# A change to a kernel

A Trainium2 kernel in raw Bass. Each change is traced through the code before it is run; then its result is given, and at the end why.

## The inputs

From the reference program:

~~~python
kernel_name = 'mk_early_fusion_embed_d1_tok_img768_r4_56ce98'
~~~

The reference program's inputs, by name, type and shape:

~~~text
x: float32 [8, 3, 96, 96]
x_txt: int32 [8, 128]
mask_BS_i1_0: int32 [8, 128]
L0_tok_conv_w: float32 [192, 3, 16, 16]
L0_tok_conv_b: float32 [192]
L0_tok_pos_table: float32 [1024, 192]
L0_txt_emb_word: float32 [8000, 192]
L0_txt_emb_pos: float32 [1024, 192]
L0_txt_emb_ln_s: float32 [192]
L0_txt_emb_ln_b: float32 [192]
L0_txt_Wq: float32 [4, 192, 192]
L0_txt_bq: float32 [4, 192]
L0_txt_Wk: float32 [4, 192, 192]
L0_txt_bk: float32 [4, 192]
L0_txt_Wv: float32 [4, 192, 192]
L0_txt_bv: float32 [4, 192]
L0_txt_Wo: float32 [4, 192, 192]
L0_txt_bo: float32 [4, 192]
L0_txt_ln1_s: float32 [4, 192]
L0_txt_ln1_b: float32 [4, 192]
L0_txt_W1: float32 [4, 192, 768]
L0_txt_b1: float32 [4, 768]
L0_txt_W2: float32 [4, 768, 192]
L0_txt_b2: float32 [4, 192]
L0_txt_ln2_s: float32 [4, 192]
L0_txt_ln2_b: float32 [4, 192]
L0_attn_w_q: float32 [192, 192]
L0_attn_w_k: float32 [192, 192]
L0_attn_w_v: float32 [192, 192]
L0_attn_w_o: float32 [192, 192]
L0_attn_b_o: float32 [192]
L0_ffn_in_weight: float32 [768, 192]
L0_ffn_in_bias: float32 [768]
L0_ffn_out_weight: float32 [768, 192]
~~~

## The kernel

This version passes the check below. Parts that the changes do not touch are left out, as marked.

~~~python
from contextlib import ExitStack
import numpy as np
import concourse.bass as bass
from concourse import mybir
F32 = mybir.dt.float32
F32R = mybir.dt.float32r
I32 = mybir.dt.int32
U32 = mybir.dt.uint32
ALU = mybir.AluOpType
ACT = mybir.ActivationFunctionType
AX_X = mybir.AxisListType.X
B, T, D, H, HD, L, FF = 8, 128, 192, 12, 16, 4, 768
IMG_SIDE, PATCH, CH = 96, 16, 3
NI = (IMG_SIDE // PATCH) ** 2
N = NI + T
NH = N // 2
# ... lines 17 to 25 left out
PAIRS = B // 2
STEPS = L * PAIRS
W = 64
# ... lines 29 to 31 left out
MASKED = -1e30
PADKEYS = W
# ... lines 34 to 38 left out
JR, JC = 3, 6
JT = 8
def program(nc, a_, out):
    ctx = ExitStack()
    with ctx:
        def sb(name, shape, dt=F32):
            return ctx.enter_context(nc.sbuf_tensor(name, shape, dt))
        def sem(name):
            return ctx.enter_context(nc.semaphore(name))
        def sems(name, n):
            return [sem(f"{name}{i}") for i in range(n)]
# ... lines 50 to 69 left out
        ids = sb("ids", [T, B], I32)
        ids_low = sb("ids_low", [T, B], I32)
        ids_up = sb("ids_up", [T, B], I32)
        rows = sb("rows", [T, B], I32)
        emb_pos = sb("emb_pos", [T, D])
        emb_ln = sb("emb_ln", [T, 2, D])
        e_stats = sb("e_stats", [T, B, 6])
        e_mv = sb("e_mv", [T, B, 2])
        e_var = sb("e_var", [T, B])
        e_rstd = sb("e_rstd", [T, B])
        mask0 = sb("mask0", [128, B, T])
        mask = sb("mask", [128, STEPS, 2, T])
# ... lines 82 to 84 left out
        hid = sb("hid", [128, STEPS + PAIRS, 2, D])
# ... lines 86 to 88 left out
        words = borrowed(4, B * D).rearrange("p (b d) -> p b d", b=B)
        patches = borrowed(8, PC * IT * IP).rearrange("p (c t) -> p c t", c=PC)
        conv_w = borrowed(13, PC * D).rearrange("p (c d) -> p c d", c=PC)
        key_mask = borrowed(16, B * T).bitcast(I32).rearrange("p (b t) -> p b t", b=B)
# ... lines 93 to 130 left out
        jpT = mask[:].rearrange("p s u t -> p (s u t)")[0:NH, 0:2 * H * N].rearrange("p (k h t) -> p k h t", k=2, h=H)
# ... lines 132 to 135 left out
        jaT = sb("jaT", [KD + 1, KT, PT])
        jz = sb("jz", [128, 3, D])
        jst = sb("jst", [128, 3, 6])
        jmv = sb("jmv", [128, 3, 2])
        jve = sb("jve", [128, 3])
        jrs = sb("jrs", [128, 3])
        jn = sb("jn", [128, 3, D])
        jx1T = sb("jx1T", [KD + 1, KT, PT])
        jf = sb("jf", [128, FC, PT])
        jout = sb("jout", [128, 3, D])
        TILES = ((0, 128, 0), (1, 128, T + IP), (2, IP, T))
        banks_s = ctx.enter_context(nc.psum_tensor("banks_s", [128, 4, 512], F32))
        banks_m = ctx.enter_context(nc.psum_tensor("banks_m", [128, 4, 512], F32))
        bank = [banks_s[:, i, :] for i in range(4)] + [banks_m[:, i, :] for i in range(4)]
        TXT = bank[4:8]
        def score_bank(i):
            return bank[(0, 1, 2, 3, 2, 3)[i]]
        def turned_bank(i):
            return bank[i % 2]
        weighed = banks_m[:, 2:4, :].rearrange("p b c -> p (b c)")
        IMG_AT = (0, 3)
        def up_at(y, c):
            return TXT[2] if c == 2 and isinstance(y, int) and y == STEPS - 1 else TXT[(3, 1, 0)[c]]
        def down_at(y):
            return TXT[2] if isinstance(y, int) and y >= STEPS - 2 else TXT[0]
        UP_IN = (5, 6, 7, 4)
        def words_in(q):
            return bank[7][:, 0:2 * D]
        def image_in(q):
            return bank[4 if q == 1 else 6][0:IP, 0:D]
        LAST = PAIRS - 1
        GROUPS = ((slice(0, T), TILES[0:1]), (slice(T, PT), TILES[1:3]))
        LAST_UP = (((6, 0, 4), (7, 4, 2)), ((3, 0, 2), (0, 2, 2), (5, 4, 2)))
        s_ids, s_embtab, s_mask, s_conv = (sem(f"s_{n}_loaded") for n in ("ids", "embtab", "mask", "conv"))
        s_jw = sem("s_joint_weights_loaded")
        s_words = sems("s_words_loaded", PAIRS)
        dma_w = {n: sem(f"s_dma_{n}") for n in ("wqk", "wv", "wo", "ln1", "w1", "w2", "ln2")}
        ok_w = {n: sem(f"s_ok_{n}") for n in ("wqk", "wv", "wo", "ln1", "w1", "w2", "ln2")}
        s_sel = sem("s_head_selectors")
        s_ident, s_vset, s_pset = sem("s_ident"), sem("s_vector_constants"), sem("s_pool_constants")
        s_ids_step, s_rows = sem("s_ids_step"), sem("s_rows_ready")
        s_e = sems("s_embedding_step", 4)
        s_img_ps = sems("s_img_psum", 2)
        s_evar, s_erstd = sem("s_evar"), sem("s_erstd")
        s_mask0, s_band, s_mask_ok = sem("s_mask0"), sem("s_band"), sem("s_mask_ready")
        s_img = [sem(f"s_img_ready{i}") for i in range(2)]
        s_hid = sem("s_hid_ready")
        s_pair_in, s_hT_ps, s_hT = sem("s_pair_in"), sem("s_hT_psum"), sem("s_hT")
        s_qk_ps = sem("s_qk_psum")
        s_qk8, s_q4, s_k4 = sem("s_first_queries_and_keys"), sem("s_last_queries"), sem("s_last_keys")
        def half_qk(s, g):
            return 2 * s + g + 1
        def scored(s, g):
            return 2 * s + g + 1
        s_v_ps, s_va = sem("s_v_psum"), sem("s_va")
        s_score, s_masked, s_max, s_centred, s_prob, s_pT_ps, s_pT, s_pv = (sem(f"s_{n}") for n in (
            "score", "masked", "max", "centred", "prob", "pT_psum", "pT", "pv"))
        def group(s, i):
            return TS * s + i + 1
        s_ot, s_ob = sem("s_weighed_copied"), sem("s_weighed_turned_back")
        def both(s, n):
            return 2 * s + n + 1
        s_norm = sems("s_norm", 3)
        s_att, s_aT_ps, s_aT, s_wo_ps = sem("s_att"), sem("s_aT_psum"), sem("s_aT"), sem("s_wo_psum")
        s_z = sems("s_z", 2)
        s_st, s_mv, s_ve, s_rs = sems("s_stats", 2), sems("s_mean_var", 2), sems("s_var_eps", 2), sems("s_rstd", 2)
        s_scl = sems("s_scaled", 2)
        s_h1, s_h1b, s_h1T_ps, s_h1T = sem("s_h1"), sem("s_h1_with_bias"), sem("s_h1T_psum"), sem("s_h1T")
        s_up, s_gelu, s_down = sems("s_up_psum", 3), sems("s_gelu", 3), sem("s_down_psum")
        s_stored = sem("s_result_stored")
        x_st, x_mv, x_ve, x_rs, x_n, x_T_ps, x_T = (sem(f"x_{n}") for n in ("stats", "mean_var", "var_eps", "rstd", "norm", "T_ps", "T"))
        j_qv_ps, j_qv, j_k_ps, j_k, j_v_ps, j_va = (sem(f"j_{n}") for n in ("qv_ps", "qv", "k_ps", "k", "v_ps", "values"))
        j_score, j_max, j_prob_s, j_pT_ps, j_pT, j_pv = (sem(f"j_{n}") for n in ("score", "max", "prob", "pT_ps", "pT", "pv"))
        def nth(b, i):
            return JT * b + i + 1
        j_ot, j_ob, j_rden, j_att, j_aT_ps, j_aT, j_wo_ps = (sem(f"j_{n}") for n in ("ot", "ob", "rden", "att", "aT_ps", "aT", "wo_ps"))
        def third(q, t):
            return 3 * q + t + 1
        j_z, j_st, j_mv, j_ve, j_rs, j_n = (sem(f"j_{n}") for n in ("z", "stats", "mean_var", "var_eps", "rstd", "norm"))
        j_x1T_ps, j_x1T, j_up, j_gelu, j_down, j_out = (sem(f"j_{n}") for n in ("x1T_ps", "x1T", "up", "gelu", "down", "out"))
        block = ctx.enter_context(nc.Block())
        @block.sync
        def _(sp):
            sp.dma_start(ids[:], a_["ids"]).then_inc(s_ids, 16)
            sp.dma_start(emb_pos[:], a_["emb_pos"]).then_inc(s_embtab, 16)
            sp.dma_start(emb_ln[:], a_["emb_ln"].partition_broadcast(T)).then_inc(s_embtab, 16)
            sp.dma_start(ident[:], a_["ident"]).then_inc(s_ident, 16)
            sp.dma_start(low_rows[:], a_["low_rows"]).then_inc(s_ident, 16)
            weights = (("wqk", s_qk_ps), ("wv", s_v_ps), ("wo", s_wo_ps), ("ln1", s_h1b), ("w1", s_up[2]), ("w2", s_z[1]), ("ln2", s_hid))
            before = {"ln2": PAIRS, "w2": 1}
            each = {"wqk": 2}
            landings = {"wqk": 144, "wv": 32, "wo": 32, "ln1": 32, "w1": 32, "w2": 16, "ln2": 16}
            def load(name, l):
                if name == "w2":
                    sp.dma_start(w2[:], a_["w2"][bass.ds(l, 1)].rearrange("o (c p) d -> p (o c) d", p=128)).then_inc(dma_w[name], 16)
                elif name == "wqk":
                    for rows_, k in ((slice(0, KD), 0), (slice(0, KD), 1), (slice(KD, KD + 1), 1)):
                        once = a_["wqkv"][bass.ds(l, 1), rows_, k, 0:2 * QKP].rearrange("o p (n c d) -> (o p) n c d", n=2 * H, c=2)
                        for lo, n, at in ((0, H, 0), (H + 8, 4, D), (H, 8, D + 64)):
                            sp.dma_start(wqk[rows_, k, at:at + n * HD].rearrange("p (n d) -> p n d", n=n), once[:, lo:lo + n, 0, :]).then_inc(dma_w[name], 16)
                elif name in ("ln1", "ln2"):
                    src = a_[name][bass.ds(l, 1)].rearrange("o a d -> (o a) d").partition_broadcast(128)
                    sp.dma_start({"ln1": ln1, "ln2": ln2}[name][:], src).then_inc(dma_w[name], 16)
                    if name == "ln1":
                        sp.dma_start(b2[:], a_["b2"][bass.ds(l, 1), :].partition_broadcast(128).rearrange("p o d -> p (o d)")).then_inc(dma_w[name], 16)
                else:
                    dst = {"wv": wv, "wo": wo, "w1": w1}[name]
                    src = {"wv": a_["wqkv"][:, :, :, 2 * QKP:2 * QKP + D], "wo": a_["wo"], "w1": a_["w1"]}[name]
                    for rows_ in (slice(0, KD), slice(KD, KD + 1)):
                        sp.dma_start(dst[rows_], src[bass.ds(l, 1), rows_].rearrange("o p k d -> (o p) k d")).then_inc(dma_w[name], 16)
# ... lines 246 to 254 stand in the diff
            sp.dma_start(img_pos[:], a_["img_pos"]).then_inc(s_conv, 16)
            loaded("wqk", 0)
            loaded("wv", 0)
            for name, _ in weights[2:]:
                load(name, 0)
            for name, _ in weights[2:]:
                loaded(name, 0)
            sp.dma_start(jwqkv[:], a_["jwqkv"]).then_inc(s_jw, 16)
            for dst, name in ((jwo, "jwo"), (jw1, "jw1")):
                for rows_ in (slice(0, KD), slice(KD, KD + 1)):
                    sp.dma_start(dst[rows_], a_[name][rows_]).then_inc(s_jw, 16)
            sp.dma_start(jw2[:], a_["jw2"].rearrange("(c p) d -> p c d", p=128)).then_inc(s_jw, 16)
            for k in range(KT):
                for c, lo in ((0, 0), (1, 2 * D)):
                    sp.dma_start(jwqv[:, k, :, c, :], a_["jwqkv"][:, k, lo:lo + D].rearrange("p (h d) -> p h d", h=H)).then_inc(s_jw, 16)
            with sp.Fori(1, L) as l:
                for name, last_use in weights:
                    sp.wait_ge(last_use, PAIRS * each.get(name, 1) * l + before.get(name, 0))
                    load(name, l)
                    loaded(name, l)
            for q in range(PAIRS):
                for u in range(2):
                    sp.wait_ge(j_out, third(q, u))
                    sp.dma_start(out[2 * q + u, NI:N], jout[:, u, :]).then_inc(s_stored, 16)
                sp.wait_ge(j_out, third(q, 2))
                for u in range(2):
                    sp.dma_start(out[2 * q + u, 0:NI], jout[u * NI:(u + 1) * NI, 2, :]).then_inc(s_stored, 16)
            sp.wait_ge(s_stored, 64 * PAIRS)
        @block.gpsimd
        def _(pool):
            g = nc.gpsimd
            def gather(p):
                for b in (2 * p, 2 * p + 1):
                    g.indirect_dma_start(words[:, b, :], None, a_["emb_word"],
                                         bass.IndirectOffsetOnAxis(ap=rows[:, b:b + 1].bitcast(U32), axis=0)
                                         ).then_inc(s_words[p], 16)
# ... lines 291 to 303 left out
                pool.wait_ge(s_ve[which], done)
                g.tensor_tensor(rs[which][:], ve[which][:], neg_half[:, 0:2], ALU.pow).then_inc(s_rs[which], 1)
            def centre_steps(s, lo, hi):
                for i in range(lo, hi):
                    pool.wait_ge(s_max, group(s, i))
                    m = mx[:, i, :].unsqueeze(2).to_broadcast([128, R, T])
                    g.tensor_tensor(ps[i][:], ps[i][:], m, ALU.subtract).then_inc(s_centred, 1)
            def with_bias(y):
                pool.wait_ge(s_h1, y + 1)
                pool.wait_ge(ok_w["ln1"], y + 1)
                pool.wait_ge(s_z[1], y + 1)
                g.tensor_tensor(h1b[:], h1[:], b2[:].unsqueeze(1).to_broadcast([128, 2, D]), ALU.add).then_inc(s_h1b, 1)
            def step(s, first=False, second=False, last=False):
                centre_steps(s, 0, 4)
                if first:
                    e_rstd_of(2)
                if not first:
                    rstd(0, s)
                centre_steps(s, 4, TS)
                if first:
                    e_rstd_of(3)
                if not first:
                    with_bias(s - 1)
                if not first and not second:
                    rstd(1, s - 1)
                if not last and (not isinstance(s, int) or s + 2 < STEPS):
                    stage(s + 2)
            pool.wait_ge(s_rows, 1)
            gather(0)
            g.memset(eps[:, 0, :], EPS_TXT)
# ... lines 334 to 348 stand in the diff
            step(0, first=True)
            step(1, second=True)
            with pool.Fori(2, STEPS - 1) as s:
                step(s)
            step(STEPS - 1, last=True)
            def x_rstd(n):
                pool.wait_ge(x_mv, n + 1)
                g.tensor_tensor(xve[:], xmv[:, :, 1], eps[:, 1, :], ALU.add).then_inc(x_ve, 1)
                pool.wait_ge(x_ve, n + 1)
                g.tensor_tensor(xrs[:], xve[:], neg_half[:], ALU.pow).then_inc(x_rs, 1)
            def j_rstd(q, tiles=slice(0, 3), n=None):
                n = q + 1 if n is None else n
                pool.wait_ge(j_mv, n)
                g.tensor_tensor(jve[:, tiles], jmv[:, tiles, 1], eps[:, 1, tiles], ALU.add).then_inc(j_ve, 1)
                pool.wait_ge(j_ve, n)
                g.tensor_tensor(jrs[:, tiles], jve[:, tiles], neg_half[:, tiles], ALU.pow).then_inc(j_rs, 1)
            x_rstd(0)
            x_rstd(1)
            rstd(0, STEPS)
            with_bias(STEPS - 1)
            rstd(1, STEPS - 1)
            x_rstd(2)
            rstd(1, STEPS)
            j_rstd(0)
            x_rstd(3)
            j_rstd(1)
            j_rstd(2)
            j_rstd(LAST, slice(0, 1), LAST + 1)
            j_rstd(LAST, slice(1, 3), LAST + 2)
        @block.scalar
        def _(act):
            a = nc.scalar
            def first_queries_and_keys(s, first):
# ... lines 382 to 384 left out
                a.activation(q8[:], TXT[2][:, 0:2 * T].rearrange("p (u t) -> p u t", u=2), ACT.Copy)
                for j in range(2):
                    i = a.activation(k8[:, :, j, :], TXT[2][:, 2 * T:4 * T].rearrange("p (u t) -> p u t", u=2), ACT.Copy, scale=sel[:, j:j + 1])
                i.then_inc(s_qk8, 1)
            def last_queries(s, first):
# ... lines 390 to 392 left out
                a.activation(q4[:], TXT[2][0:64, 0:2 * T].rearrange("p (u t) -> p u t", u=2), ACT.Copy).then_inc(s_q4, 1)
            def values(s, first):
# ... lines 395 to 397 left out
                a.activation(va[:, :, :, 0:HD], TXT[1][:, 0:2 * D].rearrange("p (u h d) -> p u h d", u=2, h=H), ACT.Copy).then_inc(s_va, 1)
            def weighed_out(y, first):
                for n, (lo, hi) in enumerate(((0, 4), (4, TS))):
                    act.wait_ge(s_pv, both(y, n))
                    if n == 0 and not first:
                        act.wait_ge(s_ob, y)
                    a.activation(ot[:, lo:hi, :], weighed[:, lo * T:hi * T].rearrange("p (i t) -> p i t", t=T), ACT.Copy).then_inc(s_ot, 1)
            def transposed_attention(y, first):
                act.wait_ge(s_aT_ps, y + 1)
                if not first:
                    act.wait_ge(s_wo_ps, y)
                a.activation(aT[0:KD, :, :], TXT[1][0:KD, :].rearrange("p (k t) -> p k t", k=KT), ACT.Copy).then_inc(s_aT, 1)
            def gelu(y, c, first=False):
                act.wait_ge(s_up[c], y + 1)
                if c == 0 and not first:
                    act.wait_ge(s_down, y)
                a.activation(f[:, 2 * c:2 * c + 2, :], up_at(y, c).rearrange("p (c t) -> p c t", c=2), ACT.Gelu).then_inc(s_gelu[c], 1)
            def prob(s, i):
                act.wait_ge(s_centred, group(s, i))
                a.activation(ps[i][:], ps[i][:], ACT.Exp, scale=SCALE).then_inc(s_prob, 1)
            def prob_T(s, i, first):
                act.wait_ge(s_pT_ps, group(s, i))
                if not first:
                    act.wait_ge(s_pv, both(s - 1, 1))
                a.activation(pT[i][:].rearrange("p r t -> p (r t)"), turned_bank(i), ACT.Copy).then_inc(s_pT, 1)
            def step(s, first, second=False, last=False):
                if not first:
                    weighed_out(s - 1, second)
                values(s, first)
                prob(s, 0)
                prob(s, 1)
                if not first:
# ... lines 430 to 441 stand in the diff
                if not last:
                    last_queries(s + 1, False)
                prob(s, 5)
                if not first:
                    gelu(s - 1, 0, second)
                prob_T(s, 4, first)
                if not first:
                    gelu(s - 1, 1)
                prob_T(s, 5, first)
                if not first:
                    gelu(s - 1, 2)
# ... lines 453 to 466 stand in the diff
                step(s, False)
            step(STEPS - 1, False, last=True)
            weighed_out(STEPS - 1, False)
            def j_queries_and_values(n, half, at):
                act.wait_ge(j_qv_ps, 2 * n + half + 1)
                if n >= 2 and half == 0:
                    act.wait_ge(j_score, 4 * n - 4)
                    act.wait_ge(j_v_ps, 3 * n - 3)
                a.activation(jqv[n % 2].rearrange("p u (t c) -> p u t c", c=H)[:, :, :, JC * half:JC * half + JC],
                             bank[at][:, 0:JR * N].rearrange("p (u t c) -> p u t c", u=2, c=JC), ACT.Copy).then_inc(j_qv, 1)
            def j_keys(n, half, at):
                act.wait_ge(j_k_ps, 2 * n + half + 1)
                if n >= 2 and half == 0:
                    act.wait_ge(j_score, 4 * n - 4)
                a.activation(jk[n % 2].rearrange("p u (t c) -> p u t c", c=H)[:, :, :, JC * half:JC * half + JC],
                             bank[at][:, 0:JR * N].rearrange("p (u t c) -> p u t c", u=2, c=JC), ACT.Copy, scale=-SCALE).then_inc(j_k, 1)
            def j_values(n, third_, at):
                act.wait_ge(j_v_ps, third(n, third_))
                if n >= 2 and third_ == 0:
                    act.wait_ge(j_pv, 2 * n - 2)
                to = jva[n % 2][:].rearrange("p u k l r d -> p (u k l) r d")[:, 4 * third_:4 * third_ + 4, :, 0:HD]
                a.activation(to, bank[at][0:NH, :].rearrange("p (i r d) -> p i r d", i=4, r=R)[:, :, :, HD:STRIP], ACT.Copy).then_inc(j_va, 1)
            def j_prob(b, *tiles):
                for i in tiles:
                    r = i % 4
                    act.wait_ge(j_max, nth(b, i))
                    if b or i >= 4:
                        act.wait_ge(j_pT_ps, nth(b, i) - 4)
                    for l in range(JR):
                        m = a.activation(jps[r][:, l, :], bank[r][0:NH, l * N:(l + 1) * N], ACT.Exp, bias=jmx[:, i, l:l + 1], scale=-1.0)
                    m.then_inc(j_prob_s, 1)
            def j_prob_T(b, *tiles):
                if b:
                    act.wait_ge(j_pv, b)
                for i in tiles:
# ... lines 502 to 504 left out
                    a.activation(to, bank[r][0:NH, 0:JR * N].rearrange("p (l k t) -> p l k t", l=JR, k=2), ACT.Copy).then_inc(j_pT, 1)
            def j_weighed(b):
# ... lines 507 to 510 left out
                src = bank[0 if b == B - 1 else 4][:, 0:JR * N].rearrange("p (l t) -> p l t", l=JR)
                a.activation(jot[:, :, T + u * NI:T + (u + 1) * NI], src[:, :, 0:NI], ACT.Copy)
                a.activation(jot[:, :, u * (T + IP):u * (T + IP) + T], src[:, :, NI:N], ACT.Copy).then_inc(j_ot, 1)
            def j_transposed_attention(q):
# ... lines 515 to 517 left out
                a.activation(jaT[0:KD], banks_m[0:KD, 0:2, 0:PT], ACT.Copy).then_inc(j_aT, 1)
            def j_last_transposed_attention(g):
# ... lines 520 to 523 left out
                a.activation(jaT[0:KD, :, cols], bank[at][0:KD, 0:2 * n].rearrange("p (k t) -> p k t", k=KT), ACT.Copy).then_inc(j_aT, 1)
# ... lines 525 to 612 left out
            for p in range(1, PAIRS):
                j_even(p)
                j_odd(p)
            j_weighed(B - 1)
# ... lines 617 to 622 left out
        def _(dve):
# ... lines 624 to 626 left out
            dve.wait_ge(s_ids, 16)
            v.tensor_scalar(ids_low[:], ids[:], 0, VOCAB, ALU.is_lt, ALU.mult).then_inc(s_ids_step, 1)
            dve.wait_ge(s_ids_step, 1)
            v.tensor_tensor(ids_up[:], ids[:], ids_low[:], ALU.add).then_inc(s_ids_step, 1)
            dve.wait_ge(s_ids_step, 2)
            v.tensor_scalar(rows[:], ids_up[:], VOCAB - 1, 0, ALU.min, ALU.max).then_inc(s_rows, 1)
            v.memset(va[:, :, :, HD:VA], 1.0)
            v.memset(va[:, :, :, VA:STRIP], 0.0)
            for t_ in jva:
                v.memset(t_[:, :, :, :, :, HD:VA], 1.0)
                v.memset(t_[:, :, :, :, :, VA:STRIP], 0.0)
            v.memset(xmv[:], 1.0)
            v.memset(jmv[:], 1.0)
            for t_ in (hT, aT, h1T, jaT, jx1T):
                i = v.memset(t_[KD:KD + 1, :, :], 1.0)
            i.then_inc(s_vset, 1)
            def embed_sum(p):
                two = slice(2 * p, 2 * p + 2)
                dve.wait_ge(s_words[p], 32)
                v.tensor_tensor(words[:, two, :], words[:, two, :], emb_pos[:].unsqueeze(1).to_broadcast([T, 2, D]), ALU.add).then_inc(s_e[0], 1)
                dve.wait_ge(s_e[0], p + 1)
                for b in (2 * p, 2 * p + 1):
                    i = v.bn_stats(e_stats[:, b, :], words[:, b, :])
                i.then_inc(s_e[1], 1)
                dve.wait_ge(s_e[1], p + 1)
                for b in (2 * p, 2 * p + 1):
                    i = v.bn_aggr(e_mv[:, b, :], e_stats[:, b, :])
                i.then_inc(s_e[2], 1)
            def embed_norm(p):
                dve.wait_ge(s_e[2], p + 1)
                for b in (2 * p, 2 * p + 1):
                    i = v.scalar_tensor_tensor(words[:, b, :], words[:, b, :], e_mv[:, b, 0:1], emb_ln[:, 0, :], ALU.subtract, ALU.mult)
                i.then_inc(s_e[3], 1)
                dve.wait_ge(s_e[3], p + 1)
                dve.wait_ge(s_erstd, p + 1)
# ... lines 662 to 671 stand in the diff
                dve.wait_ge(s_hT_ps, s + 1)
                if not first:
                    dve.wait_ge(s_v_ps, s)
                v.tensor_copy(hT[0:KD, :, :], TXT[2][0:KD, :].rearrange("p (k t) -> p k t", k=KT)).then_inc(s_hT, 1)
            def last_keys(s, first):
                dve.wait_ge(s_qk_ps, half_qk(s, 1))
                if not first:
                    dve.wait_ge(s_score, scored(s - 1, 1))
                v.tensor_tensor(k4[:], TXT[2][64:128, 0:2 * T].rearrange("p (u t) -> p u t", u=2).unsqueeze(2).to_broadcast([64, 2, 2, T]),
                                sel[64:128, :].unsqueeze(1).unsqueeze(3).to_broadcast([64, 2, 2, T]), ALU.mult).then_inc(s_k4, 1)
            def mask_and_max(s, i, first):
                dve.wait_ge(s_score, scored(s, i // 4))
                if not first:
                    dve.wait_ge(s_pT_ps, group(s - 1, i))
                m = mask[:, bass.ds(s, 1), :, :].rearrange("p o u t -> p (o u) t").unsqueeze(2).to_broadcast([128, 2, 2, T])
                v.tensor_tensor(ps[i][:].rearrange("p (u j) t -> p u j t", u=2), score_bank(i).rearrange("p (u j t) -> p u j t", u=2, j=2),
                                m, ALU.add).then_inc(s_masked, 1)
                dve.wait_ge(s_masked, group(s, i))
                v.tensor_reduce(mx[:, i, :], ps[i][:], AX_X, ALU.max).then_inc(s_max, 1)
            def padded_keys(s):
                dve.wait_ge(s_max, group(s, TS - 1))
                v.tensor_scalar(pad_sum[:], mx[:], 0.5 * MASKED, float(PADKEYS), ALU.is_lt, ALU.mult).then_inc(s_norm[0], 1)
            def normalise(s, first):
                dve.wait_ge(s_norm[0], s + 1)
                dve.wait_ge(s_ob, s + 1)
                o = weighed[:, 0:TS * T].rearrange("p (i r d) -> p i r d", i=TS, r=R)
                v.tensor_tensor(den[:], o[:, :, :, HD], pad_sum[:], ALU.add).then_inc(s_norm[1], 1)
                dve.wait_ge(s_norm[1], s + 1)
                v.reciprocal(rden[:], den[:]).then_inc(s_norm[2], 1)
                dve.wait_ge(s_norm[2], s + 1)
                if not first:
                    dve.wait_ge(s_aT_ps, s)
                for u in range(2):
                    two = slice(2 * u, 2 * u + 2)
                    i = v.tensor_tensor(att[:, u, :].rearrange("p (i j d) -> p i j d", i=TS, j=2), o[:, :, two, 0:HD],
                                        rden[:, :, two].unsqueeze(3).to_broadcast([128, TS, 2, HD]), ALU.mult)
# ... lines 708 to 720 left out
            def centred_and_scaled(w, y, ln):
# ... lines 722 to 724 left out
                for u in range(2):
                    i = v.scalar_tensor_tensor(n_[:, u, :], z[:, u, :], mv[w][:, u, 0:1], ln[:, 0, :], ALU.subtract, ALU.mult)
                i.then_inc(s_scl[w], 1)
            def divided_and_shifted(w, y, ln, dst, done):
# ... lines 729 to 731 left out
                for u in range(2):
                    i = v.scalar_tensor_tensor(dst(u), n_[:, u, :], rs[w][:, u:u + 1], ln[:, 1, :], ALU.mult, ALU.add)
# ... lines 734 to 753 left out
            def second_norm(y):
                centred_and_scaled(1, y, ln2)
                divided_and_shifted(1, y, ln2, lambda u: hid[:, bass.ds(y + PAIRS, 1), u, :].rearrange("p o d -> p (o d)"), s_hid)
# ... lines 757 to 793 left out
            def joint_in(n, t):
                return hid[:, STEPS + n, t, :] if t < 2 else img[:, n, :]
            def x_stats(n):
                dve.wait_ge(s_hid, STEPS + n + 1)
                for t, rows_, _ in TILES:
                    i = v.bn_stats(xst[0:rows_, t, :], joint_in(n, t))
                i.then_inc(x_st, 1)
                dve.wait_ge(x_st, n + 1)
                v.memset(tick[:], 0.0)
                for t, rows_, _ in TILES:
                    i = v.bn_aggr(xmv[0:rows_, t, :], xst[0:rows_, t, :])
                i.then_inc(x_mv, 1)
            def x_apply(n):
                dve.wait_ge(x_mv, n + 1)
                dve.wait_ge(x_rs, n + 1)
                if n:
                    dve.wait_ge(x_T_ps, n)
                for t, rows_, _ in TILES:
                    i = v.tensor_scalar(xn[0:rows_, t, :], joint_in(n, t), xmv[0:rows_, t, 0:1], xrs[0:rows_, t:t + 1], ALU.subtract, ALU.mult)
                i.then_inc(x_n, 1)
            def xT_copy(n, at):
                dve.wait_ge(x_T_ps, n + 1)
                if n:
                    dve.wait_ge(j_k_ps, 2 * n)
                src = (banks_s if at < 4 else banks_m)[0:KD, at % 4:at % 4 + 2, :]
                v.tensor_copy(xT[:, :, :, 0:NI], src[:, :, T:T + IP].rearrange("p k (u t) -> p k u t", u=2))
                for u in range(2):
                    i = v.tensor_copy(xT[:, :, u, NI:N], src[:, :, u * (T + IP):u * (T + IP) + T])
                i.then_inc(x_T, 1)
            dve.wait_ge(s_ident, 32)
# ... lines 824 to 835 stand in the diff
            step(STEPS - 1, False, last=True)
            def j_largest(b, *tiles):
                for i in tiles:
                    dve.wait_ge(j_score, 2 * b + i // 4 + 1)
                    if b:
                        dve.wait_ge(j_prob_s, nth(b, i) - JT)
                    s_ = bank[i % 4][0:NH, 0:JR * N].rearrange("p (l t) -> p l t", l=JR)
                    v.tensor_reduce(jmx[:, i, :], s_, AX_X, ALU.min).then_inc(j_max, 1)
            def j_normalise(q, t):
                rows_ = TILES[t][1]
                dve.wait_ge(j_ob, third(q, t))
                at = (4, 5, 6)[t] if q < LAST else (4, 1, 2)[t]
                o = bank[at][0:rows_, 0:JR * 128].rearrange("p (l r d) -> p l r d", l=JR, r=R)
                v.reciprocal(jrden[0:rows_, t], o[:, :, :, HD]).then_inc(j_rden, 1)
                dve.wait_ge(j_rden, third(q, t))
                if t == 0 and q:
                    dve.wait_ge(j_aT_ps, q)
                v.tensor_tensor(jatt[0:rows_, t, :].rearrange("p (r l d) -> p l r d", r=R, l=JR), o[:, :, :, 0:HD],
                                jrden[0:rows_, t].unsqueeze(3).to_broadcast([rows_, JR, R, HD]), ALU.mult).then_inc(j_att, 1)
            def j_stats(tiles, n):
                dve.wait_ge(j_z, n)
                for t, rows_, _ in tiles:
                    i = v.bn_stats(jst[0:rows_, t, :], jz[0:rows_, t, :])
                i.then_inc(j_st, 1)
                dve.wait_ge(j_st, n)
                v.memset(tick[:], 0.0)
                for t, rows_, _ in tiles:
                    i = v.bn_aggr(jmv[0:rows_, t, :], jst[0:rows_, t, :])
                i.then_inc(j_mv, 1)
            def j_first_sum(q):
# ... lines 866 to 890 left out
            def j_last_norm(g):
# ... lines 892 to 894 left out
                for t, rows_, _ in GROUPS[g][1]:
                    i = v.tensor_scalar(jn[0:rows_, t, :], jz[0:rows_, t, :], jmv[0:rows_, t, 0:1], jrs[0:rows_, t:t + 1], ALU.subtract, ALU.mult)
# ... lines 897 to 909 left out
            def j_norm(q):
# ... lines 911 to 914 left out
                for t, rows_, _ in TILES:
                    i = v.tensor_scalar(jn[0:rows_, t, :], jz[0:rows_, t, :], jmv[0:rows_, t, 0:1], jrs[0:rows_, t:t + 1], ALU.subtract, ALU.mult)
# ... lines 917 to 973 left out
            def j_odd(p):
# ... lines 975 to 977 left out
                if p + 2 < PAIRS:
# ... lines 979 to 987 left out
            for p in range(1, PAIRS):
# ... lines 989 to 1000 left out
        def _(pe):
# ... lines 1002 to 1004 left out
            def embed_patches(c):
                if c == 0:
                    pe.wait_ge(s_conv, 64)
# ... lines 1008 to 1050 left out
            def score(s, g, first):
# ... lines 1052 to 1060 left out
                for u in range(2):
                    for r in range(2 if g else 4):
                        rows_ = slice(PADH * r, PADH * r + PADH)
# ... lines 1064 to 1066 left out
            def transpose_probs(s, i):
                pe.wait_ge(s_prob, group(s, i))
                if i >= 2:
                    pe.wait_ge(s_pT, group(s, i - 2))
                for r in range(R):
                    m = t.transpose(turned_bank(i)[:, r * T:(r + 1) * T], ps[i][:, r, :], ident[:])
                m.then_inc(s_pT_ps, 1)
# ... lines 1074 to 1112 left out
                transposed(h1, TXT[1], T, s_h1T_ps)
            def mlp_up(y, c):
                if c == 0:
                    pe.wait_ge(s_h1T, y + 1)
                    pe.wait_ge(ok_w["w1"], y + 1)
                if c == 2 and isinstance(y, int) and y == 0:
                    pe.wait_ge(s_img[0], 1)
                elif c == 2:
                    pe.wait_ge(s_z[1], y + 1)
                for q in range(2):
                    m = 2 * c + q
                    for k in range(KT):
                        i = t.matmul(up_at(y, c)[:, q * 2 * T:(q + 1) * 2 * T], w1[0:kdim(k), k, m * 128:(m + 1) * 128],
                                     h1T[0:kdim(k), k, :], start=(k == 0), stop=(k == 1))
                i.then_inc(s_up[c], 1)
            def mlp_down(y, u):
                if u == 0:
                    for c in range(3):
                        pe.wait_ge(s_gelu[c], y + 1)
                    pe.wait_ge(ok_w["w2"], y + 1)
                for c in range(FC):
                    i = t.matmul(down_at(y)[:, u * D:(u + 1) * D], f[:, c, u * T:(u + 1) * T], w2[:, c, :], start=(c == 0), stop=(c == FC - 1))
                if u == 1:
                    i.then_inc(s_down, 1)
            def step(s, first=False, second=False, last=False):
                y = None if first else s - 1
                z = None if first or second else s - 2
                score(s, 0, first)
                if y is not None:
                    weigh(y)
# ... lines 1143 to 1158 stand in the diff
                score(s, 1, first)
                if z is not None:
                    mlp_down(z, 1)
                transpose_probs(s, 2)
                transpose_probs(s, 3)
                if first:
                    embed_patches(2)
                    embed_patches(3)
                if y is not None:
                    mlp_in(y)
                if not last:
                    project_qk8(s + 1)
                if y is not None:
                    mlp_up(y, 0)
                if not last:
                    project_qk4(s + 1)
                transpose_probs(s, 4)
                if y is not None:
                    mlp_up(y, 1)
                transpose_probs(s, 5)
                if y is not None:
                    mlp_up(y, 2)
            project_in(0)
            project_qk8(0)
            project_qk4(0)
            step(0, first=True)
            step(1, second=True)
            with pe.Fori(2, STEPS - 1) as s:
                step(s)
            step(STEPS - 1, last=True)
            def in_transposed(src, at):
                for k in range(KT):
                    for t, rows_, lo in TILES:
                        i = t_.transpose(bank[at + k][0:KD, lo:lo + rows_], src[0:rows_, t, k * KD:(k + 1) * KD], ident[0:rows_, 0:rows_])
# ... lines 1193 to 1208 left out
            def j_turn_values(n, third_, at):
                pe.wait_ge(j_qv, 2 * n + 2)
                for i in range(4):
                    u, kl = (4 * third_ + i) // JC, (4 * third_ + i) % JC
                    lo = (kl % JR) * N + (kl // JR) * NH
                    m = t.transpose(bank[at][0:NH, i * 128:(i + 1) * 128], jqv[n % 2][:, u, lo:lo + NH], ident[:])
                m.then_inc(j_v_ps, 1)
            def j_scores(b, half):
# ... lines 1217 to 1223 left out
                for l in range(JR):
                    for r in range(R):
                        rows_ = slice(STRIP * r, STRIP * r + HD)
# ... lines 1227 to 1237 left out
            def j_weigh(b):
# ... lines 1239 to 1241 left out
                at = 0 if b == B - 1 else 4
# ... lines 1243 to 1248 left out
            def j_turn_back(q, t, at):
                _, rows_, lo = TILES[t]
                for l in range(JR):
                    m = t_.transpose(bank[at][0:rows_, l * 128:(l + 1) * 128], jot[:, l, lo:lo + rows_], ident[:])
# ... lines 1253 to 1256 left out
            def j_project_words(q):
                pe.wait_ge(j_aT, q + 1)
                for t, rows_, lo in TILES[0:2]:
                    for k in range(KT):
                        i = t_.matmul(bank[7][:, t * D:(t + 1) * D], jaT[0:kdim(k), k, lo:lo + rows_], jwo[0:kdim(k), k, :], start=(k == 0), stop=(k == 1))
                i.then_inc(j_wo_ps, 1)
            def j_project_image(q):
                _, rows_, lo = TILES[2]
                for k in range(KT):
                    i = t_.matmul(bank[6][0:IP, 0:D], jaT[0:kdim(k), k, lo:lo + rows_], jwo[0:kdim(k), k, :], start=(k == 0), stop=(k == 1))
# ... lines 1267 to 1278 left out
            def j_mlp_down(q, t):
                _, rows_, lo = TILES[t]
# ... lines 1281 to 1283 left out
                for c in range(FC):
                    i = t_.matmul(to, jf[:, c, lo:lo + rows_], jw2[:, c, :], start=(c == 0), stop=(c == FC - 1))
                if t:
                    i.then_inc(j_down, 1)
            def last_transposed(src, g, at):
                n = GROUPS[g][0].stop - GROUPS[g][0].start
                for k in range(KT):
                    for t, rows_, lo in GROUPS[g][1]:
                        lo = k * n + lo - GROUPS[g][0].start
                        i = t_.transpose(bank[at][0:KD, lo:lo + rows_], src[0:rows_, t, k * KD:(k + 1) * KD], ident[0:rows_, 0:rows_])
# ... lines 1294 to 1297 left out
            def j_last_project(g):
# ... lines 1299 to 1301 left out
                for n, (t, rows_, lo) in enumerate(GROUPS[g][1]):
                    for k in range(KT):
                        i = t_.matmul(bank[4][0:rows_, n * D:(n + 1) * D], jaT[0:kdim(k), k, lo:lo + rows_], jwo[0:kdim(k), k, :],
# ... lines 1305 to 1319 left out
            def j_last_down(t):
                _, rows_, lo = TILES[t]
                pe.wait_ge(j_gelu, 4 * LAST + (2 if t == 0 else 5))
                for c in range(FC):
                    i = t_.matmul(bank[(1, 2, 4)[t]][0:rows_, 0:D], jf[:, c, lo:lo + rows_], jw2[:, c, :], start=(c == 0), stop=(c == FC - 1))
# ... lines 1325 to 1341 left out
            for u in range(2):
                mlp_down(STEPS - 2, u)
# ... lines 1344 to 1380 left out
            for u in range(2):
                mlp_down(STEPS - 1, u)
# ... lines 1383 to 1470 left out
            for p in range(1, PAIRS):
                j_even(p)
                j_odd(p)
            j_weigh(B - 1)
            j_last_mlp_in(0)
            pe.wait_ge(j_ot, B)
# ... lines 1477 to 1489 left out
def kernel(**inputs):
# ... lines 1491 to 1493 left out
    def tiles(w, bias=None):
        o = np.zeros((KD + 1, KT, w.shape[1]), w.dtype)
        o[0:KD] = w.reshape(KT, KD, -1).transpose(1, 0, 2)
        if bias is not None:
# ... lines 1498 to 1507 left out
    arrays = {
        "ids": g["x_txt"].T,
        "mask": g["mask_BS_i1_0"],
        "ident": np.eye(128, dtype=np.float32),
        "low_rows": -(np.arange(128)[:, None] % PADH // HD).astype(np.float32),
        "patches": g["x"].reshape(B, CH, side, PATCH, side, PATCH).transpose(1, 3, 5, 0, 2, 4).reshape(PW, B * NI),
# ... lines 1514 to 1519 left out
        "wqkv": np.stack([np.concatenate([tiles(heads(txt("Wq")[l]), heads(txt("bq")[l])), tiles(heads(txt("Wk")[l]), heads(txt("bk")[l])),
                                          tiles(txt("Wv")[l], txt("bv")[l])], 2) for l in range(L)]),
        "wo": np.stack([tiles(txt("Wo")[l], txt("bo")[l]) for l in range(L)]),
        "w1": np.stack([tiles(txt("W1")[l], txt("b1")[l]) for l in range(L)]),
# ... lines 1524 to 1535 left out
    out = nc.dram_tensor("out", (B, N, D), F32, kind="ExternalOutput").ap()
# ... lines 1537 to 1539 left out
~~~

## The check

Each version is built for the chip and then run in the instruction-level simulator with its race detector on. The run must end, and the outputs must be finite and agree with the reference within bounds. A version can fail by a data race, a semaphore race, a deadlock, NaN or inf, wrong values, a read of memory that it has not written, or a refusal by the build. The simulator fills memory that was never written with NaN and refuses most reads of bytes that still belong to an earlier tile. The race detector takes semaphore waits and drains, with what follows from them, as order. Queue order serves between TensorE's matmuls and transposes, except in the row-tile case below; on another engine it does not order a compute instruction's write after an earlier compute instruction's read, whatever the distance. It also counts as data races, when nothing orders them, two engines on one PSUM bank and 32-partition quadrant, reads included; two matmuls from different row tiles of one tiling mode into one bank and quadrant; and two Pool instructions in which different Q7 cores both read or both write the same 16 partitions, the cores being counted from each operand's start partition. A wait on an engine's compute instruction covers its earlier compute instructions. Most reads of SBUF or PSUM bytes last written under another tensor's name are refused, padding included.

## Change 1, to the kernel above

~~~diff
--- before.py
+++ after.py
@@ -246,9 +246,10 @@
             def loaded(name, l):
                 sp.wait_ge(dma_w[name], (l + 1) * landings[name])
                 sp.sem_inc(ok_w[name], PAIRS)
+            sp.dma_start(key_mask[:, 0:2, :], a_["mask"][0:2].partition_broadcast(128)).then_inc(s_mask, 16)
             load("wqk", 0)
             load("wv", 0)
-            sp.dma_start(key_mask, a_["mask"].partition_broadcast(128)).then_inc(s_mask, 16)
+            sp.dma_start(key_mask[:, 2:B, :], a_["mask"][2:B].partition_broadcast(128)).then_inc(s_mask, 16)
             sp.dma_start(patches, a_["patches"].rearrange("(c p) t -> p c t", p=128)).then_inc(s_conv, 16)
             sp.dma_start(conv_w, a_["conv_w"].rearrange("(c p) t -> p c t", p=128)).then_inc(s_conv, 16)
             sp.dma_start(conv_b[:], a_["conv_b"]).then_inc(s_conv, 16)
@@ -334,15 +335,18 @@
             g.memset(eps[:, 1, :], EPS_JOINT)
             g.memset(neg_half[:], -0.5).then_inc(s_pset, 1)
             gather(1)
+            def band(part, lo, hi):
+                pool.wait_ge(s_mask0, part + 1)
+                g.affine_select(out=mask0[:, lo:hi, :], in_=mask0[:, lo:hi, :], pattern=[[0, hi - lo], [-1, T]], compare_op=ALU.is_ge,
+                                fill=MASKED, base=W, channel_multiplier=1).then_inc(s_band, 1)
+                pool.wait_ge(s_band, 2 * part + 1)
+                g.affine_select(out=mask0[:, lo:hi, :], in_=mask0[:, lo:hi, :], pattern=[[0, hi - lo], [1, T]], compare_op=ALU.is_ge,
+                                fill=MASKED, base=W, channel_multiplier=-1).then_inc(s_band, 1)
+            band(0, 0, 2)
             pool.wait_ge(s_pset, 1)
             e_rstd_of(0)
-            pool.wait_ge(s_mask0, 1)
-            g.affine_select(out=mask0[:], in_=mask0[:], pattern=[[0, B], [-1, T]], compare_op=ALU.is_ge,
-                            fill=MASKED, base=W, channel_multiplier=1).then_inc(s_band, 1)
-            pool.wait_ge(s_band, 1)
-            g.affine_select(out=mask0[:], in_=mask0[:], pattern=[[0, B], [1, T]], compare_op=ALU.is_ge,
-                            fill=MASKED, base=W, channel_multiplier=-1).then_inc(s_band, 1)
             e_rstd_of(1)
+            band(1, 2, B)
             gather(2)
             gather(3)
             stage(1)
@@ -430,12 +434,14 @@
                     transposed_attention(s - 1, second)
                 prob_T(s, 0, first)
                 prob_T(s, 1, first)
-                if first:
-                    masks(slice(1, L))
                 prob(s, 2)
                 prob(s, 3)
                 prob_T(s, 2, first)
                 prob_T(s, 3, first)
+                if first:
+                    act.wait_ge(s_band, 4)
+                    masks_of_steps(1, PAIRS)
+                    masks_of_layers(slice(1, L))
                 if not last:
                     first_queries_and_keys(s + 1, False)
                 prob(s, 4)
@@ -453,14 +459,16 @@
                     a.activation(table[:], ones_row[0:1, 0:1], ACT.Exp)
             act.wait_ge(s_z[1], 1)
             a.activation(table[:], ones_row[0:1, 0:1], ACT.Exp)
-            def masks(layers):
+            def masks_of_layers(layers):
                 rest = mask[:].rearrange("p (l q) u t -> p l (q u) t", l=L)[:, layers]
                 a.activation(rest, mask0[:].unsqueeze(1).to_broadcast([128, layers.stop - layers.start, B, T]), ACT.Copy).then_inc(s_mask_ok, 1)
+            def masks_of_steps(lo, hi):
+                a.activation(mask[:, lo:hi], mask0[:, 2 * lo:2 * hi, :].rearrange("p (q u) t -> p q u t", u=2), ACT.Copy).then_inc(s_mask_ok, 1)
+            act.wait_ge(s_band, 2)
+            masks_of_steps(0, 1)
             act.wait_ge(s_sel, 1)
             first_queries_and_keys(0, True)
             last_queries(0, True)
-            act.wait_ge(s_band, 2)
-            masks(slice(0, 1))
             step(0, True)
             step(1, False, second=True)
             with act.Fori(2, STEPS - 1) as s:
@@ -662,10 +670,12 @@
                 for b in (2 * p, 2 * p + 1):
                     i = v.scalar_tensor_tensor(hid[:, p, b % 2, :], words[:, b, :], e_rstd[:, b:b + 1], emb_ln[:, 1, :], ALU.mult, ALU.add)
                 i.then_inc(s_hid, 1)
+            def mask_of(part, lo, hi):
+                dve.wait_ge(s_mask, 16 * part + 16)
+                v.tensor_scalar(mask0[:, lo:hi, :], key_mask[:, lo:hi, :], 0, MASKED, ALU.is_le, ALU.mult).then_inc(s_mask0, 1)
+            mask_of(0, 0, 2)
             dve.wait_ge(s_embtab, 32)
             embed_sum(0)
-            dve.wait_ge(s_mask, 16)
-            v.tensor_scalar(mask0[:], key_mask, 0, MASKED, ALU.is_le, ALU.mult).then_inc(s_mask0, 1)
             embed_norm(0)
             embed_sum(1)
             def hT_copy(s, first):
@@ -824,12 +834,13 @@
             v.tensor_scalar(sel[:, 0:1], low_rows[:], 1.0, None, ALU.add)
             v.tensor_scalar(sel[:, 1:2], low_rows[:], -1.0, None, ALU.mult).then_inc(s_sel, 1)
             hT_copy(0, True)
+            mask_of(1, 2, B)
             embed_norm(1)
             dve.wait_ge(s_sel, 1)
             last_keys(0, True)
             dve.wait_ge(s_mask_ok, 1)
             step(0, True)
-            dve.wait_ge(s_mask_ok, 2)
+            dve.wait_ge(s_mask_ok, 3)
             step(1, False, second=True)
             with dve.Fori(2, STEPS - 1) as s:
                 step(s, False)
@@ -1143,16 +1154,16 @@
                 project_v(s, z is not None)
                 if y is not None:
                     turn_back(y)
-                transpose_probs(s, 0)
+                if z is not None:
+                    mlp_down(z, 0)
                 if y is not None:
                     transpose_attention(y)
+                transpose_probs(s, 0)
                 transpose_probs(s, 1)
                 if y is not None:
                     project_out(y)
                 if not last:
                     project_in(s + 1)
-                if z is not None:
-                    mlp_down(z, 0)
                 if first:
                     embed_patches(0)
                     embed_patches(1)
~~~

### Trace

1. Hunks in order.
   - SP: the single `key_mask` DMA becomes two. Batches 0:2 go ahead of `load("wqk", 0)` and 2:8 go after `load("wv", 0)`, both with `.then_inc(s_mask, 16)`.
   - Pool: the two `affine_select`s on `mask0` become `band(0, 0, 2)` before `e_rstd_of(0)` and `band(1, 2, B)` after `e_rstd_of(1)`. They touch `s_mask0` and `s_band`.
   - ACT step: `masks(slice(1, L))` moves after `prob_T(s, 3)`, as `masks_of_steps(1, PAIRS)` and `masks_of_layers(slice(1, L))`, behind `s_band` 4.
   - ACT setup: `masks_of_steps(0, 1)` runs before `s_sel`, behind `s_band` 2. It touches `mask` and `s_mask_ok`.
   - DVE: `mask_of(0, 0, 2)` runs before `embed_sum(0)`; `mask_of(1, 2, B)` runs after `hT_copy(0, True)`. The second `s_mask_ok` wait goes from 2 to 3.
   - PE: `mlp_down(z, 0)` and `transpose_attention(y)` go ahead of `transpose_probs(s, 0)`. Banks are 4, 5 and 0.

2. Shapes of the split mask. `key_mask` is [128, 8, 128] int32. The first DMA fills [128, 2, 128] and the second [128, 6, 128], which together cover all eight batches. `key_mask` borrows `hid` from slot 16: 1024 words over slots of 384 words, so slots 16 to 18. `embed_norm` writes slots 0 and 1 before the second read, and `words` starts at slot 4. Nothing early overwrites the mask bytes, and the borrowed name is the same as before.

3. Counts on `s_mask`. SP issues the first DMA (+16), nine `wqk` DMAs, two `wv` DMAs, then the second mask DMA (+16). Does anything on SP wait between the two mask DMAs? `load` contains only `dma_start`s. The waits are in `loaded`, and `loaded("wqk", 0)` is called after `conv_b` and `img_pos`. So both mask DMAs can be in flight together.

4. The first wait is `mask_of(0, 0, 2)`: `dve.wait_ge(s_mask, 16 * 0 + 16)`. Can it be met by something other than the first DMA's full sixteen? The Trainium skill's DMA page says a DMA's increment is up to sixteen separate engine increments, that completion is not FIFO per issuing engine, and that two DMAs in flight on one semaphore can pass a threshold before the first has fully landed. For example, 15 increments from the first and one from the second make 16 while one engine's share of `key_mask[:, 0:2, :]` is still outstanding. The eleven DMAs in between are not order. DVE has no other wait that covers the first mask DMA: earlier it waited on `s_ids`, `s_ids_step`, and nothing tied to `s_mask`. This wait can be met by different increments, and the following `tensor_scalar` reads `key_mask[:, 0:2, :]`.

5. Does the second wait share the flaw? `mask_of(1, 2, B)` waits for 32, the sum of all increments on `s_mask`, so it is exact. Other DMA semaphores here are also waited at full totals: `s_embtab` 32, `s_ident` 32, `s_conv` 64. `s_words` has one semaphore per pair, with 32 for its two gathers. `dma_w` is drained by `loaded` before the next `load`. Of these, only the 16 on `s_mask` is below the total of the DMAs that may be in flight.

6. Pool bands. `band(0, 0, 2)` waits `s_mask0` 1, increments `s_band` to 1, waits 1, increments to 2. `band(1, 2, B)` waits `s_mask0` 2, increments to 3, waits `2 * 1 + 1` = 3, increments to 4. Patterns are [0, 2] or [0, 6] with [-1, T] and [1, T], so the batch step stays zero and the base needs no shift. DVE's write of `mask0[:, 2:8]` is disjoint from the first band. This holds.

7. ACT copies. `masks_of_steps(0, 1)` copies `mask0[:, 0:2]` to step 0, giving `s_mask_ok` 1 behind `s_band` 2. During step 0, `masks_of_steps(1, 4)` copies `mask0[:, 2:8]` as (3, 2) to steps 1 to 3, giving 2. The layers copy fills steps 4 to 15, giving 3. DVE step 0 needs 1 and step 1 waits 3. All 16 steps are written before they are read.

8. Could the new order deadlock? DVE: `mask_of(0)`, `embed_sum(0)`, `embed_norm(0)`, `embed_sum(1)`, `hT_copy`, `mask_of(1)`, `embed_norm(1)`. Pool: band 0, `e_rstd_of(0)`, `e_rstd_of(1)`, band 1. Pool's second rstd depends on `embed_sum(1)`, which precedes `hT_copy`. Band 1 depends on `mask_of(1)`, which depends on SP and on `hT_copy` of pair 0, neither needing band 1. ACT's wait for `s_band` 4 falls after `prob_T(0, 3)`. Pool reaches `step(0)` only after band 1. No cycle appears.

9. PE move of `mlp_down(z, 0)`. For s = 2, z = 0 it waits for `s_gelu[c]` at 1. ACT issues `gelu(0, 2)` at the end of its step 1, and that needs only PE's step 1. For s = 15, z = 13, `down_at` is `TXT[0]`, bank 4, last holding `up_at(13, 2)`, whose reader is that gelu. Middle trips are alike. The line that closes it is `pe.wait_ge(s_gelu[c], y + 1)`. `project_out`'s bank is not printed.

10. PE move of `transpose_attention(y)`. It fills bank 5, which ACT's `aT` copy reads back, and `values(s)` reads `TXT[1]`, the same bank, for `va`. Before the change, `transpose_probs(s, 0)` waited `s_prob`, and ACT runs `values(s)` before `prob(s, 0)`, so that wait covered the `va` copy. Now the wait comes later. The chain `s_ot`, `s_ob`, `s_att` starts at `weighed_out(s - 1)`, which precedes `values(s)` on ACT, so it does not cover the copy. Whether `transpose_attention` has its own wait on `s_va` is in lines left out. This remains a possible bank conflict, not a shown one.

11. Weighing. The fault in step 4 stands wholly in printed lines and is met at the start of the run, before any PE step with `y`. It is a threshold on `s_mask` that increments of two unordered DMAs can meet. The accompanying possible stale read is a consequence of it. The possible bank 5 conflict would come only in step 1. The forecast is a semaphore race on `s_mask`. What remains for a pass is that the detector treats the two DMAs of the one SP queue as ordered.

Verdict before the run: it fails with a semaphore race (chance of passing: 9 in 100).

### Result

The version failed with a semaphore race.

~~~text
SemaphoreRace: SP (I-69) increments semaphore 102:s_mask_loaded from 16 to 32 and is not ordered after DVE (I-1428)'s wait for it >= 16, which can be met by SP (I-57) (incremented it to 16) and also by this update: on hardware the wait may pass after either.
~~~

## Trying a fix

Step 4 found this fault. I-57 is SP's DMA into `key_mask[:, 0:2, :]`, and I-69 is the DMA into `key_mask[:, 2:B, :]`, which takes semaphore 102 from 16 to 32. I-1428 is DVE's wait for 16 in `mask_of(0, 0, 2)`. Each DMA needs its own semaphore.

~~~diff
--- before.py
+++ after.py
@@ -167,5 +167,6 @@
         GROUPS = ((slice(0, T), TILES[0:1]), (slice(T, PT), TILES[1:3]))
         LAST_UP = (((6, 0, 4), (7, 4, 2)), ((3, 0, 2), (0, 2, 2), (5, 4, 2)))
-        s_ids, s_embtab, s_mask, s_conv = (sem(f"s_{n}_loaded") for n in ("ids", "embtab", "mask", "conv"))
+        s_ids, s_embtab, s_conv = (sem(f"s_{n}_loaded") for n in ("ids", "embtab", "conv"))
+        s_mask = sems("s_mask_loaded", 2)
         s_jw = sem("s_joint_weights_loaded")
         s_words = sems("s_words_loaded", PAIRS)
@@ -247,8 +248,8 @@
                 sp.wait_ge(dma_w[name], (l + 1) * landings[name])
                 sp.sem_inc(ok_w[name], PAIRS)
-            sp.dma_start(key_mask[:, 0:2, :], a_["mask"][0:2].partition_broadcast(128)).then_inc(s_mask, 16)
+            sp.dma_start(key_mask[:, 0:2, :], a_["mask"][0:2].partition_broadcast(128)).then_inc(s_mask[0], 16)
             load("wqk", 0)
             load("wv", 0)
-            sp.dma_start(key_mask[:, 2:B, :], a_["mask"][2:B].partition_broadcast(128)).then_inc(s_mask, 16)
+            sp.dma_start(key_mask[:, 2:B, :], a_["mask"][2:B].partition_broadcast(128)).then_inc(s_mask[1], 16)
             sp.dma_start(patches, a_["patches"].rearrange("(c p) t -> p c t", p=128)).then_inc(s_conv, 16)
             sp.dma_start(conv_w, a_["conv_w"].rearrange("(c p) t -> p c t", p=128)).then_inc(s_conv, 16)
@@ -672,5 +673,5 @@
                 i.then_inc(s_hid, 1)
             def mask_of(part, lo, hi):
-                dve.wait_ge(s_mask, 16 * part + 16)
+                dve.wait_ge(s_mask[part], 16)
                 v.tensor_scalar(mask0[:, lo:hi, :], key_mask[:, lo:hi, :], 0, MASKED, ALU.is_le, ALU.mult).then_inc(s_mask0, 1)
             mask_of(0, 0, 2)
~~~

Each wait for 16 now counts the whole of one DMA and nothing else, so neither can be met by the other half of the mask. SP still issues both without waiting, and the patch adds one semaphore, which should fit. The main risk is a fault hidden so far: the moved `transpose_attention(y)` may write bank 5 while ACT's `values(s)` reads it, as step 10 feared. That depends on lines left out. Chance of passing: 73 in 100.

The patched version passed the check.

By the code, each wait now counts one whole DMA. The run bears out the cause, since the patch changes only which semaphore each mask DMA and its wait use, and it shows that the added semaphore fits; the patched version was not run on a chip. The patch cures the fault and gives up no overlap. "Each DMA needs its own semaphore" is too strong: an SP wait for 16 before the second mask DMA would also serve. The forecast's bank 5 risk was a guess at left-out lines; the check finds no conflict there.

## Why change 1 failed

The message reports an increment that is not ordered after a wait and can also meet it. The rule is that an increment which a wait does not count, and which could help to meet it in place of those that it counts, must be ordered after the wait, or after the increments that the wait counts. The queue of SP gives neither here: the packets of a DMA may be spread over several engines, and nothing is ordered across engines. Before the change one DMA was on `s_mask`, waited at its full 16. By the Trainium skill's DMA page a chip could be harmed too: `tensor_scalar` may read mask bytes that have not landed (not run).

The trace in hindsight. The forecast before the first run was right. Step 4 decided it, with step 3 showing that no SP wait separates the two mask DMAs. One clause of step 2 is false: `embed_norm(1)`, which writes slot 1, comes after `mask_of(1, 2, B)`, so only slot 0 is written before the second read. The conclusion that nothing early overwrites the mask bytes stands, if the mask is in slots 16 to 18; step 2 took the layout of `borrowed`, which is not printed, from its arguments. The counts of step 3 and the full totals of step 5 hold. Step 11's remaining doubt, that DMAs of one SP queue might count as ordered, is settled against by the message. Step 10 rested on left-out lines about `s_va`; the patched version keeps the same PE order and passed, so the check finds no conflict on bank 5 there. Step 9 left the bank of `project_out` open, and the patched version keeps that order too.

To carry over. When one DMA is split into parts that are waited for separately, check whether any wait on their shared semaphore is below the total of all the DMAs that may be in flight on it; for each such wait, give the part its own semaphore, or issue the next DMA only after that wait or after a wait for the full count of the earlier DMAs, or raise the wait to the total.
